# A change to a kernel

A Trainium2 kernel in raw Bass. Each change is traced through the code before it is run; then its result is given, and at the end why.

## The inputs

From the reference program:

~~~python
kernel_name = 'mk_decoder_postln_d4_seqx_r8_060aa7'
~~~

The reference program's inputs, by name, type and shape:

~~~text
x: float32 [32, 128, 128]
ctx_1024: float32 [32, 77, 128]
mask_SxS2_fk1: float32 [128, 77]
mask_BxSxS2_ik0: int32 [32, 128, 77]
L0_attn_Wq: float32 [128, 128]
L0_attn_Wk: float32 [128, 128]
L0_attn_Wv: float32 [128, 128]
L0_attn_Wo: float32 [128, 128]
L0_xattn_Wq1: float32 [8, 128, 16]
L0_xattn_Wk1: float32 [8, 128, 16]
L0_xattn_Wv1: float32 [8, 128, 16]
L0_xattn_Wo1: float32 [128, 128]
L0_xattn_Wq2: float32 [8, 128, 16]
L0_xattn_Wk2: float32 [8, 128, 16]
L0_xattn_Wv2: float32 [8, 128, 16]
L0_xattn_Wo2: float32 [128, 128]
L0_xattn_E1: float32 [64, 128]
L0_xattn_D1: float32 [128, 64]
L0_xattn_E2: float32 [64, 128]
L0_xattn_D2: float32 [128, 64]
L0_xattn_g1: float32 [128]
L0_xattn_b1: float32 [128]
L0_xattn_g2: float32 [128]
L0_xattn_b2: float32 [128]
L0_xattn_g3: float32 [128]
L0_xattn_b3: float32 [128]
L0_ffn_Wr: float32 [128, 32]
L0_ffn_br: float32 [32]
L0_ffn_Wg_s: float32 [128, 64]
L0_ffn_bg_s: float32 [64]
L0_ffn_Wu_s: float32 [128, 64]
L0_ffn_bu_s: float32 [64]
L0_ffn_Wd_s: float32 [64, 128]
L0_ffn_bd_s: float32 [128]
L0_ffn_Wg: float32 [32, 128, 64]
L0_ffn_bg: float32 [32, 64]
L0_ffn_Wu: float32 [32, 128, 64]
L0_ffn_bu: float32 [32, 64]
L0_ffn_Wd: float32 [32, 64, 128]
L0_ffn_bd: float32 [32, 128]
L1_attn_w_q: float32 [16, 128, 64]
L1_attn_w_k: float32 [16, 128, 64]
L1_attn_w_v: float32 [16, 128, 64]
L1_attn_w_o: float32 [1024, 128]
L1_xattn_Wq: float32 [128, 128]
L1_xattn_bq: float32 [128]
L1_xattn_Wk: float32 [128, 128]
L1_xattn_bk: float32 [128]
L1_xattn_Wv: float32 [128, 128]
L1_xattn_bv: float32 [128]
L1_xattn_Wo: float32 [128, 128]
L1_xattn_bo: float32 [128]
L1_ffn_w1_w: float32 [512, 128]
L1_ffn_w1_s: float32 [512]
L1_ffn_w2_w: float32 [512, 128]
L1_ffn_w2_s: float32 [512]
L1_ffn_h1_w: float32 [512, 512]
L1_ffn_h1_s: float32 [512]
L1_ffn_h2_w: float32 [512, 512]
L1_ffn_h2_s: float32 [512]
L1_ffn_w3_w: float32 [128, 512]
L1_ffn_w3_s: float32 [128]
L2_attn_Wq: float32 [128, 128]
L2_attn_bq: float32 [128]
L2_attn_Wk: float32 [128, 128]
L2_attn_bk: float32 [128]
L2_attn_Wv: float32 [128, 128]
L2_attn_bv: float32 [128]
L2_attn_Wp: float32 [128, 128]
L2_attn_bp: float32 [128]
L2_xattn_Wq: float32 [128, 128]
L2_xattn_bq: float32 [128]
L2_xattn_Wk: float32 [128, 128]
L2_xattn_bk: float32 [128]
L2_xattn_Wv: float32 [128, 128]
L2_xattn_bv: float32 [128]
L2_xattn_Wo: float32 [128, 128]
L2_xattn_bo: float32 [128]
L2_ffn_gate_W: float32 [8, 128]
L2_ffn_w1_e: float32 [8, 128, 512]
L2_ffn_w3_e: float32 [8, 128, 512]
L2_ffn_w2_e: float32 [8, 512, 128]
L2_ffn_w1_s: float32 [8, 128, 64]
L2_ffn_w3_s: float32 [8, 128, 64]
L2_ffn_w2_s: float32 [8, 64, 128]
L3_attn_Wq: float32 [128, 128]
L3_attn_bq: float32 [128]
L3_attn_Wk: float32 [128, 128]
L3_attn_bk: float32 [128]
L3_attn_Wv: float32 [128, 128]
L3_attn_bv: float32 [128]
L3_attn_Wo: float32 [128, 128]
L3_attn_bo: float32 [128]
L3_attn_rel_emb: float32 [511, 8]
L3_xattn_Wq: float32 [128, 128]
L3_xattn_Wk: float32 [128, 128]
L3_xattn_Wv: float32 [128, 128]
L3_xattn_Wo: float32 [128, 128]
L3_ffn_integration_weight: float32 [128]
L3_ffn_mu: float32 [128]
L3_ffn_router_w1: float32 [128, 32]
L3_ffn_router_b1: float32 [32]
L3_ffn_router_w2: float32 [32, 8]
L3_ffn_router_b2: float32 [8]
L3_ffn_halt_w1: float32 [128, 32]
L3_ffn_halt_b1: float32 [32]
L3_ffn_halt_w2: float32 [32, 1]
L3_ffn_halt_b2: float32 [1]
L3_ffn_expert_w1: float32 [8, 256, 64]
L3_ffn_expert_b1: float32 [8, 64]
L3_ffn_expert_w2: float32 [8, 64, 384]
L3_ffn_expert_b2: float32 [8, 384]
L3_ffn_shared_w1: float32 [256, 64]
L3_ffn_shared_b1: float32 [64]
L3_ffn_shared_w2: float32 [64, 384]
L3_ffn_shared_b2: float32 [384]
L3_ffn_shared_weight: float32 []
L3_ffn_refine_w1: float32 [128, 256]
L3_ffn_refine_b1: float32 [256]
L3_ffn_refine_w2: float32 [256, 128]
L3_ffn_refine_b2: float32 [128]
~~~

## The kernel

This version passes the check below. Parts that the changes do not touch are left out, as marked.

~~~python
from contextlib import ExitStack
import numpy as np
import concourse.bass as bass
from concourse import mybir
F32 = mybir.dt.float32
BF16 = mybir.dt.bfloat16
I32 = mybir.dt.int32
U32 = mybir.dt.uint32
ALU = mybir.AluOpType
ACT = mybir.ActivationFunctionType
AX = mybir.AxisListType
ENG = mybir.EngineType
P = 128
NB = 4
NG = 2
G = range(NG)
T = NB * P
H16, D8 = 16, 8
KC = 77
EPS = 1e-5
LAST = 12
L0A, L0X, L0F, L1A, L1X, L1F, L2A, L2X, L2F, L3A, L3X, L3F = range(12)
# ... lines 23 to 30 left out
        self.sem = sem
# ... lines 32 to 34 left out
def build(nc, dram, cols, out, steps):
    ctx = ExitStack()
    with ctx:
        def sb(name, shape, dt=F32):
            return ctx.enter_context(nc.sbuf_tensor(name, shape, dt))
        ps = ctx.enter_context(nc.psum_tensor("ps", [P, 8, T], F32))
# ... lines 41 to 49 left out
        x_tok = [sb(f"x_tok{g}", [P, NB, P]) for g in G]
        xT = [sb(f"xT{g}", [P, T]) for g in G]
# ... lines 52 to 57 left out
        ctxT = sb("ctxT", [P, NG * NB * KC])
        mask_i = sb("mask_i", [P, NG * NB, KC], I32)
# ... lines 60 to 68 left out
        def W(L, name, rows=P):
            o, r, c = cols[L][name]
            t = w_first[L] if L in (L0A, L0X) else (w_even if L % 2 == 0 else w_odd)
            return t[0:r, o:o + c]
        def C(name):
            o, r, c = cols["const"][name]
            return const[0:r, o:o + c]
# ... lines 76 to 86 left out
        w_loaded = {L: signal(f"weights_loaded_{L}", []) for L in range(2, 12)}
# ... lines 88 to 94 left out
        res_ready = signal("residual_ready", [("x1", 0), ("x3", 0), ("x1", 1), ("x3", 1), ("x2", 0), ("x2", 1)]
                           + pairs([L1X, L2A, L2X, L3A]))
# ... lines 97 to 99 left out
        layer_done = signal("sublayer_products_done", list(range(12)))
# ... lines 101 to 106 left out
        def pe_turn_state(pe, key, g):
            if key == "in":
                pe.wait_ge(x_loaded.sem, 16 * NG)
            else:
                pe.wait_ge(x_ready.sem, x_ready[key, g])
            for b in range(NB):
                mm = nc.tensor.transpose(ps[:, 6 + g, b * P:(b + 1) * P], src_of(key)[g][:, b, :], ident)
            mm.then_inc(xT_psum.sem, 1)
        def src_of(key):
            return y_tok if key in ("x1", "x2") else x_tok
        def act_copy_state(act, key, g, out, **kw):
            act.wait_ge(xT_psum.sem, xT_psum[key, g])
            nc.scalar.activation(out, bank(6 + g), ACT.Identity, **kw).then_inc(xT_ready.sem, 1)
# ... lines 120 to 127 left out
        def dve_normalise(dve, key, g, out):
            dve.wait_ge(rstd_ready.sem, rstd_ready[key, g])
            for b in range(NB):
                i = nc.vector.tensor_scalar(out[:, b, :], y_tok[g][:, b, :], mean_var[g][:, b, 0:1],
                                            rstd[g][:, b:b + 1], ALU.subtract, ALU.mult)
            i.then_inc(x_ready.sem, 1)
        def dve_sum(dve, key, g, residual=None, twice=False):
            dve.wait_ge(sub_ready.sem, sub_ready[key, g])
            res = x_tok[g] if residual is None else residual
            if key in ("x2", "x3", L1X, L2A, L2X, L3A):
                rk = {"x2": "x1", "x3": "x2"}.get(key, key)
                dve.wait_ge(res_ready.sem, res_ready[rk, g])
            yf = y_tok[g][:, :, :].rearrange("p b d -> p (b d)")
            rf = res[:, :, :].rearrange("p b d -> p (b d)")
            if twice:
                i = nc.vector.scalar_tensor_tensor(out=yf, in0=rf, scalar=2.0, in1=bank(6 + g),
                                                   op0=ALU.mult, op1=ALU.add)
            else:
                i = nc.vector.tensor_tensor(yf, bank(6 + g), rf, ALU.add)
            i.then_inc(sub_read.sem, 1)
            dve_moments(dve, key, g)
        def dve_norm(dve, key, g, residual=None, twice=False):
            dve_sum(dve, key, g, residual, twice)
            dve_normalise(dve, key, g, y_tok[g] if key in ("x1", "x2", "x3") else x_tok[g])
# ... lines 152 to 157 left out
        def pool_add_bias(pool, key, before, g, row):
            pool.wait_ge(xT_psum.sem, xT_psum[before, g])
            nc.gpsimd.tensor_tensor(x_tok[g][:, :, :], x_tok[g][:, :, :], each_sequence(row), ALU.add)\
# ... lines 161 to 183 left out
        def pe_l0a(pe):
            def project(j):
# ... lines 186 to 188 left out
                nc.tensor.matmul(ps[:, 7, 0:3 * P], xT[g][:, b * P:(b + 1) * P], W(L0A, "Wqkv"),
                                 start=True, stop=True).then_inc(a_proj.sem, 1)
            def cumulate(j):
# ... lines 192 to 194 left out
                nc.tensor.matmul(ps[:, j % 2, 0:P], C("causal"), a_f[j % 3][:, P:2 * P], start=True, stop=True)
                for k in range(2):
                    mm = nc.tensor.matmul(bank(2 + 2 * (j % 2) + k), C("causal"), a_kv[j % 2][:, k * T:(k + 1) * T],
                                          start=True, stop=True)
                mm.then_inc(a_cum.sem, 1)
            def project_heads(g):
                pe.wait_ge(a_on.sem, a_on[NB * g + NB - 1])
# ... lines 202 to 207 stand in the diff
                                          W(L0A, "Wo"), start=True, stop=True)
                mm.then_inc(sub_ready.sem, 1)
            for g in G:
                pe_turn_state(pe, "in", g)
# ... lines 212 to 214 left out
            for j in SEQ:
                cumulate(j)
                if j + 3 in SEQ:
# ... lines 218 to 224 stand in the diff
            v = src.rearrange("p (b q r e) -> p b q r e", b=NB, q=4, r=4)
            for r in range(4):
                d = dst[g][0:keys, :, r, :].rearrange("p b (q r e) -> p b q r e", q=4, r=4)
                i = nc.scalar.activation(d[:, :, :, r, :], v[:, :, :, r, :], ACT.Copy)
            return i
        def act_l0a(act):
            def elu_parts(j):
# ... lines 232 to 234 left out
                nc.scalar.activation(a_ex[j % 2], ps[:, 7, 0:2 * P], ACT.Relu, scale=-1.0)
# ... lines 236 to 238 left out
                nc.scalar.activation(a_ex[j % 2], a_ex[j % 2], ACT.Exp, scale=-1.0).then_inc(a_elu.sem, 1)
            for g in G:
                act_copy_state(act, "in", g, xT[g][:, :])
            for j in SEQ:
                elu_parts(j)
# ... lines 244 to 252 stand in the diff
                if j >= 3:
                    dve.wait_ge(a_cum.sem, a_cum[j - 3])
                nc.vector.tensor_tensor(a_f[j % 3], a_ex[j % 2], a_re[j % 2], ALU.add).then_inc(a_feat.sem, 1)
            def heads(j):
# ... lines 257 to 260 left out
                kv = ps[:, 2 + 2 * u:4 + 2 * u, :].rearrange("p k (h e d) -> p (k h) e d", e=8, d=8)
                qb = q.rearrange("p (h o d) -> p h o d", o=1, d=8).to_broadcast([P, 16, 8, 8])
                nc.vector.tensor_tensor(a_kq[u], ps[:, u, 0:P], q, ALU.mult)
                nc.vector.tensor_tensor(a_pr[u].rearrange("p (h e d) -> p h e d", e=8, d=8), kv, qb, ALU.mult)\
# ... lines 265 to 278 left out
            for j in SEQ:
                if j + 2 in SEQ:
# ... lines 281 to 288 stand in the diff
                if j >= 2:
                    pool.wait_ge(a_cum.sem, a_cum[j - 2])
# ... lines 291 to 294 left out
                if j == 7:
                    pool_rstd(pool, L0A, 0)
            pool_rstd(pool, L0A, 1)
# ... lines 298 to 326 left out
        def x_state(n, g):
            return xT[g] if n == 0 else x_yT[g]
        def pe_l0x(pe):
# ... lines 330 to 332 left out
            def project(n, j):
                g, b = divmod(j, NB)
                if b == 0:
                    if n == 0 and g:
                        pe_turn_state(pe, L0A, g)
                    key = L0A if n == 0 else "x1"
                    if n == 1:
                        pe_turn_state(pe, "x1", g)
# ... lines 341 to 345 left out
                cs = slice(b * P, (b + 1) * P)
                if n == 0:
                    mm = nc.tensor.matmul(ps[:, j % 2, 0:3 * P], xT[g][:, cs], W(L0X, "qkv0"), start=True, stop=True)
                else:
                    nc.tensor.matmul(ps[:, j % 2, 0:P], x_yT[g][:, cs], W(L0X, "qkv1")[:, 0:P], start=True, stop=True)
                    if j == 0:
                        pe.wait_ge(ctx_loaded.sem, 32)
                    mm = nc.tensor.matmul(ps[0:KC, j % 2, P:3 * P], ctxT[:, j * KC:(j + 1) * KC],
                                          W(L0X, "qkv1")[:, P:3 * P], start=True, stop=True)
                mm.then_inc(x_qkv.sem, 1)
            def kv(n, j):
# ... lines 357 to 361 left out
                rows = P if n == 0 else KC
# ... lines 363 to 392 left out
            for i in range(len(X2) + 2):
# ... lines 394 to 397 left out
                if i < len(X2):
                    kv(*X2[i])
                if i >= 2:
                    out(*X2[i - 2])
                if i == 14:
                    pe_turn_state(pe, "x2", 0)
# ... lines 404 to 408 left out
            pe_turn_state(pe, "x2", 1)
            hidden(1)
            down(1)
            nc.tensor.drain().then_inc(layer_done.sem, 1)
        def act_l0x(act):
            act.wait_ge(x_fold.sem, 1)
            nc.scalar.activation(x_M[0], ps[:, 4, 0:P], ACT.Copy)
            nc.scalar.activation(x_M[1], ps[:, 4, P:2 * P], ACT.Copy, scale=0.5).then_inc(x_M_ready.sem, 1)
            def ffn_state(g):
                act_copy_state(act, "x2", g, x_yT[g], scale=W(L0X, "g2c"), bias=W(L0X, "b2c"))
            def ffn_gate(g):
                act.wait_ge(x_hp.sem, x_hp[g])
                nc.scalar.activation(x_th[g], bank(4 + g), ACT.Tanh, scale=0.5).then_inc(x_tn.sem, 1)
            def copy_state(n, g):
                if n == 0:
                    act_copy_state(act, L0A, g, xT[g][:, :])
                else:
                    act_copy_state(act, "x1", g, x_yT[g], scale=W(L0X, "g1c"), bias=W(L0X, "b1c"))
            for i, (n, j) in enumerate(X2):
# ... lines 428 to 430 left out
                nc.scalar.activation(x_D[j % 2], x_D[j % 2], ACT.Exp, scale=0.5).then_inc(x_exp.sem, 1)
# ... lines 432 to 444 left out
        def dve_l0x(dve):
            def shift(n, j):
# ... lines 447 to 452 left out
                if n == 0:
                    early = C("early").rearrange("p (o e) -> p o e", o=1).to_broadcast([P, 8, 16])
# ... lines 455 to 475 left out
            def blocks(n, j):
# ... lines 477 to 479 left out
                nc.vector.tensor_tensor(x_A, ps[:, 2, 0:P], C("block16"), ALU.mult).then_inc(x_Am.sem, 1)
            def spread(n, j):
# ... lines 482 to 485 left out
                msk = C("head16").rearrange("p (h o q) -> p h o q", o=1, q=1).to_broadcast([P, 8, 16, 8])
# ... lines 487 to 492 left out
            def last_sum(g):
# ... lines 494 to 497 left out
                nc.vector.tensor_tensor(y_tok[g][:, :, :], y_tok[g][:, :, :], x_tok[g][:, :, :], ALU.add)
                dve_moments(dve, L0X, g)
            norms = {6: ("x1", 0), 10: ("x1", 1), 14: ("x2", 0)}
# ... lines 501 to 506 stand in the diff
                if i:
                    blocks(*X2[i - 1])
                if i < len(X2):
                    soft(*X2[i])
                if i in norms:
                    dve_normalise(dve, *norms[i], y_tok[norms[i][1]])
# ... lines 513 to 515 left out
            dve_sum(dve, "x3", 0, x_res[0])
            dve_normalise(dve, "x3", 0, y_tok[0])
            last_sum(0)
            dve_sum(dve, "x2", 1, x_res[1])
            dve_normalise(dve, L0X, 0, x_tok[0])
            dve_normalise(dve, "x2", 1, y_tok[1])
# ... lines 522 to 524 left out
            dve_norm(dve, "x3", 1, x_res[1])
            last_sum(1)
            dve_normalise(dve, L0X, 1, x_tok[1])
        def pool_l0x(pool):
# ... lines 529 to 534 left out
            for g in G:
                pool_rstd(pool, "x1", g)
                affine("x1", g, 1)
                nc.gpsimd.tensor_tensor(x_tok[g][:, :, :], x_tok[g][:, :, :], each_sequence(W(L0X, "b3")), ALU.add)\
# ... lines 539 to 590 left out
        def pe_l0f_route(pe, g):
            if g == 0:
                pe.wait_ge(w_loaded[L0F].sem, 16)
            pe_turn_state(pe, L0X, g)
            pe.wait_ge(xT_ready.sem, xT_ready[L0X, g])
            for b in range(NB):
                mm = nc.tensor.matmul(ps[:, 4 + g, 32 * b:32 * b + 32], xT[g][:, b * P:(b + 1) * P],
                                      W(L0F, "Wr"), start=True, stop=True)
            mm.then_inc(f_route.sem, 1)
        def pe_l0f(pe):
# ... lines 601 to 649 left out
            nc.tensor.drain().then_inc(layer_done.sem, 1)
# ... lines 651 to 653 left out
        def act_affinity(act, g):
            act.wait_ge(f_bias.sem, f_bias[g])
            nc.scalar.activation(f_rep[g], f_lg[g], ACT.Tanh, scale=0.5).then_inc(f_tanh.sem, 1)
# ... lines 657 to 681 left out
        def copy_result(act, g):
            act.wait_ge(f_acc.sem, f_acc[g])
            nc.scalar.activation(f_sT[g], bank(6 + g), ACT.Identity, bias=W(L0F, "bds")).then_inc(f_copied.sem, 1)
# ... lines 685 to 709 left out
        def dve_l0f(dve):
            dve.wait_ge(w_loaded[L0F].sem, 16)
# ... lines 712 to 715 left out
            for i, (g, p) in enumerate(FP):
# ... lines 717 to 735 left out
                if i == NP + 3:
                    dve_norm(dve, L0F, 0)
            dve_norm(dve, L0F, 1)
# ... lines 739 to 751 left out
        BU = [(g, c) for g in G for c in range(8)]
        NU = len(BU)
# ... lines 754 to 756 left out
        b_qk = signal("b_queries_keys", [(i, w) for i in range(NU) for w in "qk"])
        b_qkc = signal("b_queries_keys_copied", [(i, w) for i in range(NU) for w in "qk"])
        b_sc = signal("b_scores", range(NU))
        b_sub = signal("b_less_max", range(NU))
        b_exp = signal("b_exp", range(NU))
        b_rs = signal("b_sums", range(NU))
        b_nm = signal("b_probs", range(NU))
        b_pt = signal("b_probs_turned", range(NU))
        b_ea = signal("b_turned_low", range(NU))
        b_ed = signal("b_turned_high", range(NU))
        b_zp = signal("b_heads", range(NU))
        b_zc = signal("b_heads_copied", range(NU))
        b_acc = signal("b_projected", range(NU))
        b_copied = signal("b_result_copied", list(G))
        def pe_l1a(pe):
            pe.wait_ge(w_loaded[L1A].sem, 16)
            def values(g):
                for b in range(NB):
# ... lines 775 to 780 left out
                    for k in range(2):
                        mm = nc.tensor.matmul(bank(4 + k), xT[g][:, b * P:(b + 1) * P],
                                              W(L1A, "Wv")[:, T * k:T * k + T], start=True, stop=True)
                    mm.then_inc(b_vp.sem, 1)
            def project(i):
# ... lines 786 to 791 left out
                nc.tensor.matmul(bank(4), W(L1A, "Wq")[:, c * P:(c + 1) * P], xT[g][:, :], start=True, stop=True)\
# ... lines 793 to 795 left out
                nc.tensor.matmul(bank(5), W(L1A, "Wk")[:, c * P:(c + 1) * P], xT[g][:, :], start=True, stop=True)\
                    .then_inc(b_qk.sem, 1)
            def scores(i):
                pe.wait_ge(b_qkc.sem, b_qkc[i, "k"])
                if i:
                    pe.wait_ge(b_sub.sem, b_sub[i - 1])
                for b in range(NB):
                    for h in range(2):
                        cs = slice(b * P, (b + 1) * P)
                        mm = nc.tensor.matmul(ps[:, h, cs],
                                              b_q[i % 2][64 * h:64 * h + 64, cs], b_k[i % 2][64 * h:64 * h + 64, cs],
# ... lines 807 to 816 left out
            def heads(i):
# ... lines 818 to 820 left out
                if i + 3 < NU:
# ... lines 822 to 834 left out
                                 start=(c == 0), stop=(c == 7)).then_inc(b_acc.sem, 1)
            pe_turn_state(pe, L0F, 0)
# ... lines 837 to 845 stand in the diff
                    out(i - 4)
                if i == 5:
                    pe_turn_state(pe, L0F, 1)
# ... lines 849 to 851 left out
                if i + 1 < NU:
                    project(i + 1)
                if 0 <= i - 2 < NU:
# ... lines 855 to 858 left out
            nc.tensor.drain().then_inc(layer_done.sem, 1)
        b_sub_T = [Carve(0).take(T), arena[0][:, T:2 * T]]
        def act_l1a(act):
# ... lines 862 to 875 left out
            act_copy_state(act, L0F, 0, xT[0][:, :])
            values(0)
            project(0)
            for i in range(NU + 5):
                if 0 <= i - 3 < NU:
# ... lines 881 to 884 left out
                if i < NU:
                    act.wait_ge(b_sub.sem, b_sub[i])
                    nc.scalar.activation(b_P[i % 3], b_P[i % 3], ACT.Exp, scale=0.125).then_inc(b_exp.sem, 1)
                if i == 5:
                    act_copy_state(act, L0F, 1, xT[1][:, :])
                if i == 10:
                    values(1)
                if i + 1 < NU:
                    project(i + 1)
                if 0 <= i - 2 < NU:
                    act.wait_ge(b_pt.sem, b_pt[i - 2])
                    nc.scalar.activation(b_PT[:, 0:4, :], bank(2).rearrange("p (m q) -> p m q", m=4), ACT.Copy)\
# ... lines 897 to 903 stand in the diff
                if i >= 3:
                    dve.wait_ge(b_pt.sem, b_pt[i - 3])
# ... lines 906 to 908 left out
                nc.vector.tensor_tensor(b_P[i % 3], s, bcast(b_max[i % 2], P), ALU.subtract).then_inc(b_sub.sem, 1)
# ... lines 910 to 919 left out
            for i in range(NU + 5):
                if i < NU:
# ... lines 922 to 924 left out
                if 0 <= i - 1 < NU:
                    sums(i - 1)
                if 0 <= i - 2 < NU:
                    dve.wait_ge(b_pt.sem, b_pt[i - 2])
# ... lines 929 to 937 stand in the diff
                if i == 13:
                    pool_rstd(pool, L1A, 0)
            pool_rstd(pool, L1A, 1)
        SMALL = [L1X, L2X, L3A, L3X]
# ... lines 942 to 948 stand in the diff
        c_zero = signal("c_zeroed", lg)
        c_mask = signal("c_mask_columns", SMALL)
# ... lines 951 to 964 left out
        def buffers(L):
# ... lines 966 to 968 left out
            nk = P if L == L3A else KC
            if L == L3A:
                e = Carve(0, w_even, cols[L3X]["_width"])
# ... lines 972 to 979 left out
                m["bk"] = a.take(4)
                m["rs"] = a.take(4)
                m["P"] = [o.take(8 * nk).rearrange("p (m k) -> p m k", m=8) for _ in range(3)]
            else:
# ... lines 984 to 986 left out
                m["k"] = [a.take(NB * 4 * KC).rearrange("p (b r k) -> p b r k", b=NB, r=4) for g in G]
                m["neg"] = a.take(NG * NB * KC).rearrange("p (b k) -> p b k", k=KC)
                m["bk"] = a.take(4)
# ... lines 990 to 995 left out
        CB = {L: buffers(L) for L in SMALL}
        PREV = {L1X: L1A, L2X: L2A, L3A: L2F, L3X: L3A}
        def scores_view(L, u):
            nk = CB[L]["nk"]
            return ps[:, 2 * (u % 2):2 * (u % 2) + 2, 0:4 * nk].rearrange("p o (r k) -> p o r k", k=nk)
        def pe_probs_turn(pe, L, u):
            m = CB[L]
# ... lines 1003 to 1008 left out
                mm = nc.tensor.transpose(ps[0:nk, 4 + h // 4, (h % 4) * P:(h % 4 + 1) * P], m["P"][u % 3][:, h, :],
                                         ident)
            mm.then_inc(c_pt.sem, 1)
        def pe_heads(pe, L, u):
            m = CB[L]
# ... lines 1014 to 1018 left out
            if u % 8 == 0:
                pe.wait_ge(c_vc.sem, c_vc[L, g])
# ... lines 1021 to 1028 left out
        def pe_project_heads(pe, L, g):
            pe.wait_ge(c_oc.sem, c_oc[L, g])
            for b in range(NB):
                mm = nc.tensor.matmul(ps[:, 6 + g, b * P:(b + 1) * P], CB[L]["oT"][g][:, b * P:(b + 1) * P],
                                      W(L, "Wo"), start=True, stop=True)
            mm.then_inc(sub_ready.sem, 1)
        def act_exp(act, L, u, scale):
            act.wait_ge(c_sub.sem, c_sub[L, u])
            p = CB[L]["P"][u % 3]
            nc.scalar.activation(p, p, ACT.Exp, scale=scale).then_inc(c_exp.sem, 1)
        def act_turned(act, L, u):
# ... lines 1040 to 1042 left out
            nk = CB[L]["nk"]
            nc.scalar.activation(CB[L]["PT"][0:nk, 0:4, :], ps[0:nk, 4, :].rearrange("p (m q) -> p m q", m=4),
                                 ACT.Copy).then_inc(c_ea.sem, 1)
        def act_heads(act, L, g):
            act.wait_ge(c_pv.sem, c_pv[L, 8 * g + 7])
            kw = {} if L == L3X else {"bias": W(L, "bv")}
            nc.scalar.activation(CB[L]["oT"][g], bank(6 + g), ACT.Identity, **kw).then_inc(c_oc.sem, 1)
        def dve_less_max(dve, L, u):
            m = CB[L]
# ... lines 1052 to 1058 left out
            if L in (L2X, L3X):
                j = u // 2
                neg = m["neg"][:, j if L == L3X else 0, :].rearrange("p (r k) -> p r k", r=1).to_broadcast([P, 4, KC])
                scale = float(np.float32(8.0) ** np.float32(0.5 if L == L3X else -0.5))
                for o in range(2):
                    nc.vector.scalar_tensor_tensor(out=p4[:, o, :, :], in0=s[:, o, :, :], scalar=scale, in1=neg,
# ... lines 1065 to 1075 left out
        def dve_sums(dve, L, u):
            m = CB[L]
# ... lines 1078 to 1081 left out
        def dve_turned(dve, L, u):
            nk = CB[L]["nk"]
# ... lines 1084 to 1086 left out
            nc.vector.tensor_copy(CB[L]["PT"][0:nk, 4:8, :], ps[0:nk, 5, :].rearrange("p (m q) -> p m q", m=4))\
                .then_inc(c_ed.sem, 1)
        def pool_probs(pool, L, u):
            m = CB[L]
# ... lines 1091 to 1108 stand in the diff
                    nc.tensor.matmul(bank(6 + g), W(L, "Wq"), xT[g][:, :], start=True, stop=True)\
                        .then_inc(c_qp.sem, 1)
                def scores(u):
# ... lines 1112 to 1118 stand in the diff
                    if u >= 2:
                        pe.wait_ge(c_sub.sem, c_sub[L, u - 2])
                    for i in range(2):
                        r = 32 * (2 * half + i)
                        mm = nc.tensor.matmul(ps[:, 2 * (u % 2) + i, 0:4 * KC], m["q"][g][r:r + 32, b * P:(b + 1) * P],
                                              m["k"][g][r:r + 32, b, :, :], start=True, stop=True,
# ... lines 1125 to 1130 stand in the diff
                    if i < 16:
                        scores(i)
                    if 0 <= i - 3:
# ... lines 1134 to 1139 left out
                nc.tensor.drain().then_inc(layer_done.sem, 1)
            return run
        def act_context(L):
# ... lines 1143 to 1160 stand in the diff
                    if i < 16:
                        act_exp(act, L, i, scale)
                    if 0 <= i - 2:
                        act_turned(act, L, i - 2)
                    if i == 11:
                        act_heads(act, L, 0)
                act_heads(act, L, 1)
            return run
# ... lines 1169 to 1183 stand in the diff
                        i = nc.vector.tensor_copy(m["q"][g], bank(6 + g))
                    else:
                        i = nc.vector.tensor_scalar(m["q"][g], bank(6 + g), W(L, "bq"), None, ALU.add)
                    i.then_inc(c_qc.sem, 1)
                queries(0)
                for i in range(16 + 2):
# ... lines 1190 to 1197 left out
                    if i == 13:
                        dve_norm(dve, L, 0)
                dve_norm(dve, L, 1)
            return run
# ... lines 1202 to 1209 stand in the diff
                    if u == 7 and L != L3X:
                        pool_add_bias(pool, L, PREV[L], 1, W(L, "bo"))
                    pool_probs(pool, L, u)
# ... lines 1213 to 1233 left out
        def pe_l1f(pe):
            pe.wait_ge(w_loaded[L1F].sem, 16)
            for i, (g, c) in enumerate(GC):
                if c == 0:
                    pe_turn_state(pe, L1X, g)
                    pe.wait_ge(xT_ready.sem, xT_ready[L1X, g])
                if i >= 2:
                    pe.wait_ge(g_in.sem, i - 1)
                for k, w in ((0, "w1"), (2, "w2")):
                    mm = nc.tensor.matmul(bank(k + i % 2), W(L1F, w)[:, c * P:(c + 1) * P], xT[g][:, :],
# ... lines 1244 to 1266 left out
            nc.tensor.drain().then_inc(layer_done.sem, 1)
        def act_l1f(act):
            act.wait_ge(g_const.sem, 1)
            for i, (g, c) in enumerate(GC):
                if c == 0:
                    act_copy_state(act, L1X, g, xT[g][:, :])
# ... lines 1273 to 1275 left out
                nc.scalar.activation(g_th[i % 2], bank(i % 2), ACT.Tanh, scale=g_s1h[:, c:c + 1]).then_inc(g_tanh.sem, 1)
            for s, (w, dst) in enumerate((("h1", g_y), ("h2", g_h))):
                for g, c in GC:
                    act.wait_ge(g_mm.sem, g_mm[s, g, c])
                    nc.scalar.activation(dst[g][:, c, :], bank(4 + c % 2), ACT.Gelu, scale=W(L1F, w + "s")[:, c:c + 1])\
                        .then_inc(g_gelu.sem, 1)
            for g in G:
                act.wait_ge(g_acc.sem, g_acc[g])
                nc.scalar.activation(g_sT[g], bank(6 + g), ACT.Identity, scale=W(L1F, "w3s")).then_inc(g_copied.sem, 1)
        def dve_l1f(dve):
            dve.wait_ge(w_loaded[L1F].sem, 16)
# ... lines 1287 to 1298 left out
            for g in G:
                dve_norm(dve, L1F, g)
# ... lines 1301 to 1310 left out
        d_pr = signal("d_projected", [(w, g) for g in G for w in ("q", "kv")])
# ... lines 1312 to 1317 left out
        d_oc = signal("d_heads_copied", list(G))
        def pe_l2a(pe):
            pe.wait_ge(w_loaded[L2A].sem, 16)
            for g in G:
                pe_turn_state(pe, L1F, g)
                pe.wait_ge(xT_ready.sem, xT_ready[L1F, g])
                nc.tensor.matmul(bank(3 * g), W(L2A, "Wq"), xT[g][:, :], start=True, stop=True).then_inc(d_pr.sem, 1)
                for b in range(NB):
                    mm = nc.tensor.matmul(ps[:, 3 * g + 1 + b // 2, (b % 2) * 256:(b % 2) * 256 + 256],
                                          xT[g][:, b * P:(b + 1) * P], W(L2A, "Wkv"), start=True, stop=True)
# ... lines 1328 to 1334 left out
            for g in G:
                pe.wait_ge(d_blk.sem, d_blk[g])
                for b in range(NB):
# ... lines 1338 to 1349 stand in the diff
                act_copy_state(act, L1F, g, xT[g][:, :])
            for g in G:
                for w, buf in (("q", d_e[g]), ("k", d_f[g])):
                    act.wait_ge(d_min.sem, d_min[w, g])
                    nc.scalar.activation(buf, buf, ACT.Exp).then_inc(d_exp.sem, 1)
# ... lines 1355 to 1360 stand in the diff
                dve.wait_ge(d_pr.sem, d_pr["q", g])
                nc.vector.tensor_scalar(d_q[g], bank(3 * g), W(L2A, "bq"), None, ALU.add)
                nc.vector.drain()
                nc.vector.tensor_scalar(d_e[g], d_q[g], 0.0, None, ALU.min).then_inc(d_min.sem, 1)
                dve.wait_ge(d_pr.sem, d_pr["kv", g])
                kv = ps[:, 3 * g + 1:3 * g + 3, :].rearrange("p o (b n) -> p (o b) n", b=2)
                bkv = W(L2A, "bkv").rearrange("p (o n) -> p o n", o=1).to_broadcast([P, NB, 2 * P])
                nc.vector.tensor_tensor(d_kv[g].rearrange("p b w d -> p b (w d)"), kv, bkv, ALU.add)
# ... lines 1369 to 1377 left out
            for g in G:
                dve.wait_ge(d_kvp.sem, d_kvp[g])
                blk = C("block8").rearrange("p (o d) -> p o d", o=1).to_broadcast([P, NB, P])
# ... lines 1381 to 1389 stand in the diff
                pool_rstd(pool, L2A, g)
        c = Carve(0)
# ... lines 1392 to 1418 left out
        def top_two(lg, top, idx, idf, sel):
# ... lines 1420 to 1427 left out
            iota = C("iota8").rearrange("p (o e) -> p o e", o=1).to_broadcast([P, NB, 8])
            for k in range(2):
                i = nc.vector.tensor_tensor(sel[:, k, :, :], idf[:, :, k:k + 1].to_broadcast([P, NB, 8]), iota,
                                            ALU.is_equal)
            nc.vector.drain()
            return i
        def pe_l2f(pe):
            pe.wait_ge(w_loaded[L2F].sem, 16)
            def route(g):
                pe_turn_state(pe, L2X, g)
                pe.wait_ge(xT_ready.sem, xT_ready[L2X, g])
                if g:
                    pe.wait_ge(e_xs.sem, e_xs[0, 0])
                for b in range(NB):
                    mm = nc.tensor.matmul(ps[:, 5, 8 * b:8 * b + 8], xT[g][:, b * P:(b + 1) * P], W(L2F, "gate"),
# ... lines 1443 to 1457 left out
            def gate_up(i):
# ... lines 1459 to 1466 left out
                else:
                    m = n - 32
                    w1, w3 = W(L2F, "w1s")[:, m * P:(m + 1) * P], W(L2F, "w3s")[:, m * P:(m + 1) * P]
                    x3 = xT[g][:, :]
                nc.tensor.matmul(bank(i % 2), w1, xT[g][:, :], start=True, stop=True)
# ... lines 1472 to 1496 left out
            nc.tensor.drain().then_inc(layer_done.sem, 1)
# ... lines 1498 to 1524 left out
        def dve_l2f(dve):
# ... lines 1526 to 1546 left out
            def weighted(g, e):
# ... lines 1548 to 1552 left out
                nc.vector.tensor_tensor(e_xw[e % 2], bank(4), xT[g][:, :], ALU.mult).then_inc(e_xs.sem, 1)
# ... lines 1554 to 1588 left out
        def pe_l3a(pe):
            pe.wait_ge(w_loaded[L3A].sem, 16)
            for g in G:
                pe_turn_state(pe, L2F, g)
                pe.wait_ge(xT_ready.sem, xT_ready[L2F, g])
                nc.tensor.matmul(bank(6 + g), W(L3A, "Wq"), xT[g][:, :], start=True, stop=True).then_inc(c_qp.sem, 1)
                nc.tensor.matmul(bank(4 + g), W(L3A, "Wk"), xT[g][:, :], start=True, stop=True).then_inc(r_k.sem, 1)
# ... lines 1596 to 1598 left out
                    mm = nc.tensor.matmul(ps[:, 6 + g, b * P:(b + 1) * P], xT[g][:, b * P:(b + 1) * P], W(L3A, "Wv"),
                                          start=True, stop=True)
# ... lines 1601 to 1613 left out
            def scores(u):
                j, half = divmod(u, 2)
                g, b = divmod(j, NB)
                if u == 0:
                    pe.wait_ge(r_ea.sem, RB // 2)
                    pe.wait_ge(r_ed.sem, RB // 2)
                    pe.wait_ge(c_kc.sem, c_kc[L3A, 1])
# ... lines 1621 to 1641 left out
            nc.tensor.drain().then_inc(layer_done.sem, 1)
# ... lines 1643 to 1646 left out
        def act_l3a(act):
            for g in G:
                act_copy_state(act, L2F, g, xT[g][:, :])
            act.wait_ge(c_mask.sem, c_mask[L3A])
            for g in G:
# ... lines 1652 to 1655 left out
                i.then_inc(c_kc.sem, 1)
            for g in G:
                act.wait_ge(r_v.sem, r_v[g])
                act.wait_ge(c_zero.sem, c_zero[L3A, g])
                act_values(g, P, R["v"], bank(6 + g)).then_inc(c_vc.sem, 1)
# ... lines 1661 to 1674 left out
        def dve_l3a(dve):
            dve.wait_ge(w_loaded[L3A].sem, 16)
# ... lines 1677 to 1679 left out
            nc.vector.tensor_scalar(R["bk"], R["rs"], W(L3A, "bk"), None, ALU.mult).then_inc(c_mask.sem, 1)
# ... lines 1681 to 1711 left out
        def pool_l3a(pool):
            pool.wait_ge(layer_done.sem, layer_done[L2F])
            for g in G:
                nc.gpsimd.memset(R["v"][g], 0.0).then_inc(c_zero.sem, 1)
# ... lines 1716 to 1783 left out
        def pe_l3f(pe):
            pe.wait_ge(w_loaded[L3F].sem, 16)
# ... lines 1786 to 1868 left out
            for g in G:
# ... lines 1870 to 1872 left out
                pe.wait_ge(xT_ready.sem, xT_ready[L3X, g])
# ... lines 1874 to 1905 left out
            nc.tensor.drain().then_inc(layer_done.sem, 1)
        def act_l3f(act):
            def take(item, out, rows=P, f=ACT.Copy, **kw):
                act.wait_ge(i_staged.sem, i_staged[item])
                nc.scalar.activation(out, bank(staged_bank(item))[0:rows, :], f, **kw).then_inc(i_taken.sem, 1)
# ... lines 1911 to 1918 left out
            def gates(s, j):
# ... lines 1920 to 1929 left out
                nc.scalar.activation(i_sp[q % 2], i_sp[q % 2], ACT.Ln, bias=1.0).then_inc(i_act.sem, 1)
                act.wait_ge(i_ctl.sem, i_ctl[q, 2])
                nc.scalar.activation(i_tg[q % 2], bank(o + 2), ACT.Tanh, scale=0.5).then_inc(i_act.sem, 1)
                if it:
                    act.wait_ge(i_ctl.sem, i_ctl[q, 0])
                    nc.scalar.activation(i_ta[q % 2], bank(o), ACT.Tanh, scale=0.5).then_inc(i_act.sem, 1)
# ... lines 1936 to 1939 left out
            act.wait_ge(w_loaded[L3F].sem, 16)
# ... lines 1941 to 1975 left out
        def dve_l3f(dve):
            dve.wait_ge(w_loaded[L3F].sem, 16)
# ... lines 1978 to 1985 left out
            nc.vector.tensor_scalar(i_b2f, i_b2[:, 0, :], C("res4")[0:24, 0:1], None, ALU.mult)
            nc.vector.drain()
            nc.vector.scalar_tensor_tensor(out=i_b2f, in0=i_b2[:, 1, :], scalar=C("res4")[0:24, 1:2], in1=i_b2f,
                                           op0=ALU.mult, op1=ALU.add)
            nc.vector.drain()
            nc.vector.scalar_tensor_tensor(out=i_b2x, in0=i_b2[:, 2, :], scalar=C("res4")[0:24, 2:3], in1=i_b2f,
                                           op0=ALU.mult, op1=ALU.add)
# ... lines 1993 to 2084 left out
        def pool_l3f(pool):
            def mask(s):
# ... lines 2087 to 2120 left out
        for L, fs in ((L0X, (pe_l0x, act_l0x, dve_l0x, pool_l0x)), (L0F, (pe_l0f, act_l0f, dve_l0f, pool_l0f)),
                      (L1A, (pe_l1a, act_l1a, dve_l1a, pool_l1a)),
                      (L1X, (pe_context(L1X), act_context(L1X), dve_context(L1X), pool_context(L1X))),
                      (L1F, (pe_l1f, act_l1f, dve_l1f, pool_l1f)), (L2A, (pe_l2a, act_l2a, dve_l2a, pool_l2a)),
                      (L2X, (pe_context(L2X), act_context(L2X), dve_context(L2X), pool_context(L2X))),
                      (L2F, (pe_l2f, act_l2f, dve_l2f, pool_l2f)), (L3A, (pe_l3a, act_l3a, dve_l3a, pool_l3a)),
# ... lines 2127 to 2148 left out
        with nc.Fori(0, steps) as step:
            with nc.Block() as block:
                @block.sync
                def _(sp):
# ... lines 2153 to 2162 left out
                    for L in range(2, last):
                        if L >= 4:
                            sp.wait_ge(layer_done.sem, layer_done[L - 2])
# ... lines 2166 to 2168 left out
                        sp.dma_start(t[:, 0:cols[L]["_width"]], dram[f"w{L}"]).then_inc(w_loaded[L].sem, 16)
                    for g in G:
                        k = [L0A, L0X, L0F, L1A, L1X, L1F, L2A, L2X, L2F, L3A, L3X, L3F][last - 1]
                        sp.wait_ge(x_ready.sem, x_ready[k, g])
                        sp.dma_start(out[bass.ds(NG * NB * step + NB * g, NB), :, :].rearrange("b t d -> t b d"),
                                     x_tok[g][:, :, :]).then_inc(stored.sem, 16)
# ... lines 2175 to 2193 left out
def arrange(inp):
# ... lines 2195 to 2249 left out
    def scale(n):
# ... lines 2251 to 2319 left out
~~~

## The check

Each version is built for the chip and then run in the instruction-level simulator with its race detector on. The run must end, and the outputs must be finite and agree with the reference within bounds. A version can fail by a data race, a semaphore race, a deadlock, NaN or inf, wrong values, a read of memory that it has not written, or a refusal by the build. The simulator fills memory that was never written with NaN and refuses most reads of bytes that still belong to an earlier tile.

## Change 1, to the kernel above

~~~diff
--- before.py
+++ after.py
@@ -202,6 +202,8 @@
                 for b in range(NB):
                     mm = nc.tensor.transpose(ps[:, 6 + g, b * P:(b + 1) * P], a_o[g][:, b, :], ident)
                 mm.then_inc(a_turn.sem, 1)
+                if g:
+                    pe_turn_state(pe, L0A, 0)
                 pe.wait_ge(a_oc.sem, a_oc[g])
                 for b in range(NB):
                     mm = nc.tensor.matmul(ps[:, 6 + g, b * P:(b + 1) * P], a_oT[g][:, b * P:(b + 1) * P],
@@ -218,7 +220,6 @@
                     project(j + 3)
                 if j == 5:
                     project_heads(0)
-            pe_turn_state(pe, L0A, 0)
             project_heads(1)
             nc.tensor.drain().then_inc(layer_done.sem, 1)
         def act_values(g, keys, dst, src):
@@ -244,9 +245,9 @@
                 if j == 7:
                     act.wait_ge(a_turn.sem, a_turn[0])
                     nc.scalar.activation(a_oT[0], bank(6), ACT.Copy).then_inc(a_oc.sem, 1)
-            act_copy_state(act, L0A, 0, xT[0][:, :])
             act.wait_ge(a_turn.sem, a_turn[1])
             nc.scalar.activation(a_oT[1], bank(7), ACT.Copy).then_inc(a_oc.sem, 1)
+            act_copy_state(act, L0A, 0, xT[0][:, :])
         def dve_l0a(dve):
             def features(j):
                 dve.wait_ge(a_elu.sem, a_elu[j])
@@ -281,8 +282,9 @@
                     features(j + 2)
                 heads(j)
                 if j == 6:
-                    dve_norm(dve, L0A, 0)
-            dve_norm(dve, L0A, 1)
+                    dve_sum(dve, L0A, 0)
+            dve_normalise(dve, L0A, 0, x_tok[0])
+            dve_sum(dve, L0A, 1)
         def pool_l0a(pool):
             for j in SEQ:
                 pool.wait_ge(a_feat.sem, a_feat[j])
@@ -501,6 +503,8 @@
             for i in range(len(X2) + 1):
                 if i < len(X2):
                     shift(*X2[i])
+                if i == 0:
+                    dve_normalise(dve, L0A, 1, x_tok[1])
                 if i in norms:
                     key, g = norms[i]
                     dve_sum(dve, key, g, None if key == "x1" else x_res[g])
@@ -837,9 +841,14 @@
             pe.wait_ge(xT_ready.sem, xT_ready[L0F, 0])
             values(0)
             project(0)
-            for i in range(NU + 5):
+            for i in range(NU + 4):
                 if i < NU:
                     scores(i)
+                if i == NU + 1:
+                    pe.wait_ge(b_sub.sem, b_sub[NU - 1])
+                    pe_context_part(pe, L1X, "k")
+                if i == NU + 3:
+                    pe_context_part(pe, L1X, "v")
                 if 0 <= i - 3 < NU:
                     heads(i - 3)
                 if 0 <= i - 4 < NU:
@@ -897,7 +906,10 @@
                         .then_inc(b_ea.sem, 1)
                 if i == 12:
                     result(0)
+                if i == NU + 2:
+                    act_context_part(act, L1X, "k")
             result(1)
+            act_context_part(act, L1X, "v")
         def dve_l1a(dve):
             def less_max(i):
                 dve.wait_ge(b_sc.sem, b_sc[i])
@@ -929,9 +941,11 @@
                     nc.vector.tensor_copy(b_PT[:, 4:8, :], bank(3).rearrange("p (m q) -> p m q", m=4))\
                         .then_inc(b_ed.sem, 1)
                 if i == 14:
+                    dve_context_columns(dve, L1X)
                     dve_norm(dve, L1A, 0, twice=True)
             dve_norm(dve, L1A, 1, twice=True)
         def pool_l1a(pool):
+            pool_context_zero(pool, L1X)
             for i in range(NU):
                 pool.wait_ge(b_rs.sem, b_rs[i])
                 nc.gpsimd.tensor_tensor(b_P[i % 3], b_P[i % 3], bcast(b_sum[i % 3], P), ALU.mult).then_inc(b_nm.sem, 1)
@@ -942,7 +956,7 @@
         U = range(16)
         us = [(L, u) for L in SMALL for u in U]
         lg = [(L, g) for L in SMALL for g in G]
-        cl = [(L, g) for L in (L1X, L2X, L3X) for g in G]
+        cl = [(L, w, g) for L in (L1X, L2X, L3X) for w in "kv" for g in G]
         c_kvp = signal("c_context_kv", cl)
         c_kc = signal("c_keys_copied", lg)
         c_vc = signal("c_values_copied", lg)
@@ -1091,18 +1105,56 @@
             pool.wait_ge(c_rs.sem, c_rs[L, u])
             nc.gpsimd.tensor_tensor(m["P"][u % 3], m["P"][u % 3], bcast(m["sum"][u % 3], m["nk"]), ALU.mult)\
                 .then_inc(c_nm.sem, 1)
+        def pe_context_part(pe, L, w):
+            for g in G:
+                if w == "k":
+                    if g == 0:
+                        pe.wait_ge(w_loaded[L].sem, 16)
+                    cs = slice(g * NB * KC, (g + 1) * NB * KC)
+                    mm = nc.tensor.matmul(ps[:, g, 0:NB * KC], W(L, "Wk"), ctxT[:, cs], start=True, stop=True)
+                else:
+                    pe.wait_ge(c_kc.sem, c_kc[L, g])
+                    for b in range(NB):
+                        k0 = (g * NB + b) * KC
+                        mm = nc.tensor.matmul(ps[0:KC, g, b * P:(b + 1) * P], ctxT[:, k0:k0 + KC], W(L, "Wv"),
+                                              start=True, stop=True)
+                mm.then_inc(c_kvp.sem, 1)
+        def act_context_part(act, L, w):
+            m = CB[L]
+            if w == "k":
+                act.wait_ge(c_mask.sem, c_mask[L])
+            for g in G:
+                act.wait_ge(c_kvp.sem, c_kvp[L, w, g])
+                if w == "k":
+                    for r in range(4):
+                        kw = {} if L == L3X else {"bias": m["bk"][:, r:r + 1]}
+                        i = nc.scalar.activation(m["k"][g][:, :, r, :],
+                                                 ps[:, g, 0:NB * KC].rearrange("p (b k) -> p b k", b=NB),
+                                                 ACT.Identity, scale=C("res4")[:, r:r + 1], **kw)
+                    i.then_inc(c_kc.sem, 1)
+                else:
+                    act.wait_ge(c_zero.sem, c_zero[L, g])
+                    act_values(g, KC, m["v"], ps[0:KC, g, :]).then_inc(c_vc.sem, 1)
+        def dve_context_columns(dve, L):
+            m = CB[L]
+            dve.wait_ge(w_loaded[L].sem, 16)
+            if L != L3X:
+                nc.vector.tensor_scalar(m["bk"], C("res4"), W(L, "bk"), None, ALU.mult)
+            if L == L2X:
+                nc.vector.tensor_scalar(m["neg"][:, 0, :], W(L, "mask"), -1000000000.0, None, ALU.mult)
+            if L == L3X:
+                nc.vector.tensor_scalar(m["neg"], mask_i[:, :, :], 0.0, float(np.finfo(np.float32).min),
+                                        ALU.is_equal, ALU.mult)
+            nc.vector.drain().then_inc(c_mask.sem, 1)
+        def pool_context_zero(pool, L):
+            pool.wait_ge(layer_done.sem, layer_done[L - 2])
+            for g in G:
+                nc.gpsimd.memset(CB[L]["v"][g][0:KC, :, :, :], 0.0).then_inc(c_zero.sem, 1)
         def pe_context(L):
             m = CB[L]
             def run(pe):
-                pe.wait_ge(w_loaded[L].sem, 16)
-                for g in G:
-                    cs = slice(g * NB * KC, (g + 1) * NB * KC)
-                    nc.tensor.matmul(ps[:, g, 0:NB * KC], W(L, "Wk"), ctxT[:, cs], start=True, stop=True)
-                    for b in range(NB):
-                        k0 = (g * NB + b) * KC
-                        mm = nc.tensor.matmul(ps[0:KC, 4 + g, b * P:(b + 1) * P], ctxT[:, k0:k0 + KC], W(L, "Wv"),
-                                              start=True, stop=True)
-                    mm.then_inc(c_kvp.sem, 1)
+                if L == L3X:
+                    pe_context_part(pe, L, "k")
                 def queries(g):
                     pe_turn_state(pe, PREV[L], g)
                     pe.wait_ge(xT_ready.sem, xT_ready[PREV[L], g])
@@ -1112,7 +1164,6 @@
                     j, half = divmod(u, 2)
                     g, b = divmod(j, NB)
                     if u == 0:
-                        pe.wait_ge(c_kc.sem, c_kc[L, 1])
                         pe.wait_ge(c_vc.sem, c_vc[L, 1])
                     if u % 8 == 0:
                         pe.wait_ge(c_qc.sem, c_qc[L, g])
@@ -1125,6 +1176,8 @@
                                               tile_position=(r, 0))
                     mm.then_inc(c_sc.sem, 1)
                 queries(0)
+                if L == L3X:
+                    pe_context_part(pe, L, "v")
                 for i in range(16 + 3):
                     if i == 5:
                         queries(1)
@@ -1143,18 +1196,11 @@
             m = CB[L]
             scale = float(1.0 / np.sqrt(np.float32(8.0))) if L == L1X else 1.0
             def run(act):
-                act.wait_ge(c_mask.sem, c_mask[L])
-                for g in G:
-                    act.wait_ge(c_kvp.sem, c_kvp[L, g])
-                    for r in range(4):
-                        kw = {} if L == L3X else {"bias": m["bk"][:, r:r + 1]}
-                        i = nc.scalar.activation(m["k"][g][:, :, r, :],
-                                                 ps[:, g, 0:NB * KC].rearrange("p (b k) -> p b k", b=NB),
-                                                 ACT.Identity, scale=C("res4")[:, r:r + 1], **kw)
-                    i.then_inc(c_kc.sem, 1)
-                    act.wait_ge(c_zero.sem, c_zero[L, g])
-                    act_values(g, KC, m["v"], ps[0:KC, 4 + g, :]).then_inc(c_vc.sem, 1)
+                if L == L3X:
+                    act_context_part(act, L, "k")
                 act_copy_state(act, PREV[L], 0, xT[0][:, :])
+                if L == L3X:
+                    act_context_part(act, L, "v")
                 for i in range(16 + 2):
                     if i == 5:
                         act_copy_state(act, PREV[L], 1, xT[1][:, :])
@@ -1169,15 +1215,8 @@
         def dve_context(L):
             m = CB[L]
             def run(dve):
-                dve.wait_ge(w_loaded[L].sem, 16)
-                if L != L3X:
-                    nc.vector.tensor_scalar(m["bk"], C("res4"), W(L, "bk"), None, ALU.mult)
-                if L == L2X:
-                    nc.vector.tensor_scalar(m["neg"][:, 0, :], W(L, "mask"), -1000000000.0, None, ALU.mult)
                 if L == L3X:
-                    nc.vector.tensor_scalar(m["neg"], mask_i[:, :, :], 0.0, float(np.finfo(np.float32).min),
-                                            ALU.is_equal, ALU.mult)
-                nc.vector.drain().then_inc(c_mask.sem, 1)
+                    dve_context_columns(dve, L)
                 def queries(g):
                     dve.wait_ge(c_qp.sem, c_qp[L, g])
                     if L == L3X:
@@ -1202,8 +1241,8 @@
         def pool_context(L):
             m = CB[L]
             def run(pool):
-                for g in G:
-                    nc.gpsimd.memset(m["v"][g][0:KC, :, :, :], 0.0).then_inc(c_zero.sem, 1)
+                if L == L3X:
+                    pool_context_zero(pool, L)
                 if L != L3X:
                     pool_add_bias(pool, L, PREV[L], 0, W(L, "bo"))
                 for u in U:
@@ -1338,12 +1377,15 @@
                     mm = nc.tensor.matmul(ps[:, 3 * g + 1, b * P:(b + 1) * P], d_KV[g][:, b * P:(b + 1) * P],
                                           d_q[g][:, b * P:(b + 1) * P], start=True, stop=True)
                 mm.then_inc(d_op.sem, 1)
+            pe.wait_ge(d_oc.sem, d_oc[0])
+            pe_context_part(pe, L2X, "k")
             for g in G:
                 pe.wait_ge(d_oc.sem, d_oc[g])
                 for b in range(NB):
                     mm = nc.tensor.matmul(ps[:, 6 + g, b * P:(b + 1) * P], d_oT[g][:, b * P:(b + 1) * P],
                                           W(L2A, "Wo"), start=True, stop=True)
                 mm.then_inc(sub_ready.sem, 1)
+            pe_context_part(pe, L2X, "v")
             nc.tensor.drain().then_inc(layer_done.sem, 1)
         def act_l2a(act):
             for g in G:
@@ -1355,6 +1397,8 @@
             for g in G:
                 act.wait_ge(d_op.sem, d_op[g])
                 nc.scalar.activation(d_oT[g], bank(3 * g + 1), ACT.Copy).then_inc(d_oc.sem, 1)
+            for w in "kv":
+                act_context_part(act, L2X, w)
         def dve_l2a(dve):
             dve.wait_ge(w_loaded[L2A].sem, 16)
             for g in G:
@@ -1381,9 +1425,11 @@
                 nc.vector.tensor_tensor(d_KV[g].rearrange("p (b d) -> p b d", b=NB),
                                         bank(3 * g).rearrange("p (b d) -> p b d", b=NB), blk, ALU.mult)\
                     .then_inc(d_blk.sem, 1)
+            dve_context_columns(dve, L2X)
             for g in G:
                 dve_norm(dve, L2A, g)
         def pool_l2a(pool):
+            pool_context_zero(pool, L2X)
             for g in G:
                 pool_add_bias(pool, L2A, L1F, g, W(L2A, "bo"))
             for g in G:
~~~

### Trace

1. The diff, in its order.
   - `project_heads(1)` now contains `pe_turn_state(pe, L0A, 0)` (bank 6), placed between the turn of `a_o[1]` (bank 7) and the wait on `a_oc[1]`.
   - ACT copies `a_oT[1]` before the L0A state goes to `xT[0]`.
   - DVE splits `dve_norm` of L0A. Sum 0 is at j == 6, normalise 0 and sum 1 come after the loop, and normalise 1 is in L0X after `shift` 0.
   - L1A: the PE loop goes from 21 to 20 trips, with L1X keys at i == 17 and values at i == 19 (banks 0, 1). ACT takes keys at 18 and values after `result(1)`. DVE columns are at 14, and the Pool memset comes first.
   - `c_kvp` is keyed (L, w, g).
   - Four helpers are added. L2X parts move into L2A, and L3X keeps its parts but reorders them.

2. L0A on PE: can the new wait inside `project_heads(1)` lock?
   - The turn waits for `x_ready[L0A, 0]`, incremented by `dve_normalise(dve, L0A, 0, x_tok[0])` after DVE's loop.
   - That needs Pool's rstd at j == 7, which needs the moments of `dve_sum` at j == 6, which needs `sub_ready[L0A, 0]` from `project_heads(0)` at j == 5.
   - None of these needs group 1's projection. DVE reaches `dve_sum(dve, L0A, 1)` only after normalise 0, so PE is released first.
   - ACT waits for `a_turn[1]`, incremented before the turn, and then increments `a_oc[1]`. No cycle forms.

3. Bank 6 and `xT[0]` in L0A.
   - Bank 6 held the projection of group 0, read by DVE's sum. `x_ready` comes after that sum, so the overwrite is ordered.
   - `xT[0]` is rewritten by ACT after it has waited for `xT_psum[L0A, 0]`. The group 0 projections precede that on PE, whose matmuls complete in order.
   - The counting order of `xT_psum` stays in 0, in 1, L0A 0.

4. Late normalise 1: who needs it before DVE gets there?
   - PE needs it in `if n == 0 and g: pe_turn_state(pe, L0A, g)`, first for j = 4. DVE's `shift` for X2[0] needs only an early projection.
   - Its inputs `y_tok[1]` and `mean_var[1]` get no printed writer between the sum and the normalise. `rstd_ready` comes from Pool after the moments, so the DVE write to DVE read has a semaphore chain.
   - `x_ready` order is kept: the first "x1" is at i == 6.
   - Lines 447-452 and 529-534 are left out, so what else `shift` or Pool waits on is not shown.

5. The L1A trip count. NU = 16. `heads(i - 3)` ends at i = 18 and `out(i - 4)` at i = 19, so trip 20 had no unit left among the printed conditions. Dropping it loses nothing visible.

6. L1X keys in banks 0 and 1.
   - At i == 17 PE waits for `b_sub[15]`, after which DVE's subtraction has read the last scores.
   - The maximum of the same unit is earlier on DVE and feeds that subtraction. The last `scores(15)` was PE trip 15.
   - The 308 columns fit one bank (1232 of 2048 bytes). Each matmul writes a single bank with `start=True`, and the operands are SBUF fp32.

7. Does any engine wait in a circle around trips 17-19?
   - PE 17: keys, `heads(14)`, `out(13)`, turn 15.
   - ACT 17 takes the low half of turn 15 and DVE takes the high half.
   - PE 18: `heads(15)`, `out(14)`. ACT 18 handles head 15 and then the keys, needing `c_mask[L1X]`, which DVE gives at trip 14 before its norm.
   - PE 19: values wait for `c_kc[L1X, 0]` and then `[L1X, 1]`, both from ACT 18, which needs nothing of PE 19. Then `out(15)` runs.
   - ACT's `result(1)` waits for that accumulation and takes the values afterwards. PE's last turn of the result needs only `b_copied[1]`, which precedes the values on ACT. The order is open-ended, not circular.

8. Are values written over keys still being read?
   - `c_kc[L, g]` sits on the fourth ACT read of bank g, and the PE values of bank g wait for it. Strict FIFO makes the last of four stand for the earlier ones.
   - The values are 77 partitions by 512 columns, one bank.
   - In L1X, `scores(0)` overwrites banks 0, 1 after `c_vc[L, 1]`. The removed `c_kc[L, 1]` wait is inside the value part, which every layer runs on PE first.

9. Semaphore values. `cl` gives k0, k1, v0, v1 per layer, and PE increments in that order: L1X, L2X, L3X. `c_kc`, `c_vc` and `c_zero` follow L1X, L2X, L3A, L3X on ACT and Pool. `c_mask` on DVE does the same. Every count has one incrementing engine in one order.

10. Weights and the early waits.
    - SP loads L = 4 after `layer_done[L0F]`, so DVE's trip 14 and PE's trip 17 do not wait on L1A's own end.
    - L = 7 follows `layer_done[L1F]`, earlier than L2A's uses. Parity puts L1X in `w_even` beside L1A in `w_odd`, and L2X in `w_odd` beside L2A in `w_even`.
    - Pool's read of `bo` is reached through `xT_psum`, after PE waited for the weights. The queries' `Wq` has the same PE wait, and `bq` has DVE's.

11. SBUF lifetime: do L1X's `k`, `v`, `bk` fall on live L1A data?
    - Pool waits for `layer_done[L - 2]`, which frees what L0F used. ACT and DVE writes follow `w_loaded[L1X]`, itself behind the same event.
    - The visible danger is `b_sub_T`, `Carve(0).take(T), arena[0][:, T:2 * T]`, the first 2T columns of arena 0, used in L1A.
    - If a carve for L1X put `k` or `v` there, values would be destroyed. Lines 966-968, 984-986 and 990-995 are left out. `k` is preceded by three unseen lines, where two T-wide queries would fit; this cannot be established.
    - The same holds for L2A's buffers against L2X's. No printed overlap exists.

12. L2A banks.
    - Keys go to banks 0 and 1 after `d_oc[0]`. Bank 1 held group 0's heads, just copied by ACT. Bank 0 was last read by DVE into `d_KV[0]`, and PE waited for `d_blk[0]`.
    - Group 1's heads are in bank 4, which is untouched. Values follow `c_kc` in banks 0, 1, while the projections use 6 and 7.
    - DVE makes the columns after both `d_KV` and before the norms, so ACT's `c_mask` wait ends. PE issues both projections before waiting for `c_kc`, so DVE's norm is not held.

13. L3X.
    - PE: keys, `queries(0)`, values. ACT: keys, state 0, values. DVE gives the columns first, and Pool's wait for L2F is long met.
    - PE's `xT_ready` wait needs ACT past the keys, which PE has already issued. Banks 0 and 1 at the layer's start are as in the former first matmuls, whose readers finish before L3A's final heads and projections. Bank 6 for the query is separate.

14. Operand rules. The memsets and bias adds on Pool touch SBUF only. ACT reads PSUM and writes SBUF, and DVE's columns are SBUF to SBUF. The helper names are looked up when the engine bodies run, by which time `CB` and the helpers are defined.

15. Weighing. No fault is found in the printed waits, banks or counts. The riskiest new access is the L1X key matmul into banks 0 and 1 during L1A, closed by `pe.wait_ge(b_sub.sem, b_sub[NU - 1])`. The values over the keys are closed by `pe.wait_ge(c_kc.sem, c_kc[L, g])`. What remains is the unseen arena layout, where an overlap would show as a race or wrong values. The forecast is that the version passes.

Verdict before the run: it passes the check (chance of passing: 80 in 100).

### Result

The version passed the check.

## Why change 1 passed

A near version deadlocked:

~~~text
DeadlockException: Deadlock detected!
simulate(): machine quiescent with 56 timeline(s) still parked — deadlock:
  core 0 I-157: parked on SemWait { wait: SyncWait { sync_type: semaphore, id: 115, ant_name: Some("x_ready"), wait_mode: sem_ge_imm, wait_value: Some(29), wait_reg: None }, receive_overhead_ns: 0 }
  core 0 I-3813: parked on SemWait { wait: SyncWait { sync_type: semaphore, id: 182, ant_name: Some("c_keys_copied"), wait_mode: sem_ge_imm, wait_value: Some(7), wait_reg: None }, receive_overhead_ns: 29 }
[cut]
~~~

From that version to this one:

~~~diff
--- before.py
+++ after.py
@@ -1155,6 +1155,5 @@
             def run(pe):
                 if L == L3X:
-                    for w in "kv":
-                        pe_context_part(pe, L, w)
+                    pe_context_part(pe, L, "k")
                 def queries(g):
                     pe_turn_state(pe, PREV[L], g)
@@ -1178,4 +1177,6 @@
                     mm.then_inc(c_sc.sem, 1)
                 queries(0)
+                if L == L3X:
+                    pe_context_part(pe, L, "v")
                 for i in range(16 + 3):
                     if i == 5:
@@ -1196,8 +1197,9 @@
             scale = float(1.0 / np.sqrt(np.float32(8.0))) if L == L1X else 1.0
             def run(act):
+                if L == L3X:
+                    act_context_part(act, L, "k")
                 act_copy_state(act, PREV[L], 0, xT[0][:, :])
                 if L == L3X:
-                    for w in "kv":
-                        act_context_part(act, L, w)
+                    act_context_part(act, L, "v")
                 for i in range(16 + 2):
                     if i == 5:
~~~

The easiest place to break is L3X, where the values now use the same banks 0 and 1 as the keys. PE's value part therefore waits at `pe.wait_ge(c_kc.sem, c_kc[L, g])`. This version has PE issue keys, then `queries(0)`, then values. ACT runs `act_context_part(act, L, "k")` before `act_copy_state(act, PREV[L], 0, xT[0][:, :])`, so ACT increments `c_kc` before it waits for the state turn.

The near version had PE issue both parts before `queries(0)`, while ACT copied the state before its keys. PE then waited for ACT's key copy, and ACT waited on `xT_psum` for a turn that PE issues only in `queries(0)`. The message's `c_keys_copied` wait for 7 fits this: two increments each for L1X, L2X and L3A make 6, and L3X group 0 is the seventh. The `x_ready` wait for 29 is likely the final store waiting behind the stall. The message does not print ACT's own wait, so that half of the circle is read from the code.

The deciding rule comes from the code: each engine runs its own instruction stream in order, so a wait must not precede the instruction that the other engine needs in order to satisfy it. In L1X and L2X the parts run inside the preceding sublayer, ahead of `queries(0)` and of ACT's state copy.

The trace in hindsight. Step 13 decided it: it orders PE and ACT in L3X and says why `queries(0)` is reached and served. Its chain is short, and it did not single out this place as the riskiest. Step 15 ranked the L1X key matmul first instead. Steps 4, 6, 7 (the result's last turn), 11 and 13 (the readers of banks 0 and 1 before L3X) rest partly on left-out lines. The pass settles for the simulator step 11's doubt about the arena and step 4's about what `shift` and Pool wait on. It settles nothing about the chip, which was not run.

To carry over. When a copy that frees a bank is put between two matmul parts, write both engines' orders side by side and check that neither waits for the other's copy or turn before issuing what that one needs.
